# A change to a kernel

A Trainium2 kernel in raw Bass. Each change is traced through the code before it is run; then its result is given, and at the end why.

## The inputs

From the reference program:

~~~python
kernel_name = 'mk_flamingo_gated_d4_seqx_r4_73cd3e'
~~~

The reference program's inputs, by name, type and shape:

~~~text
x: float32 [16, 128, 256]
ctx_1024: float32 [16, 128, 256]
mask_BxSxS2_ik1: int32 [16, 128, 128]
g_xattn: float32 [4]
g_ffn: float32 [4]
L0_ffn_norm1_w: float32 [256]
L0_ffn_Wq: float32 [256, 256]
L0_ffn_Wk: float32 [256, 64]
L0_ffn_Wv: float32 [256, 64]
L0_ffn_Wo: float32 [256, 256]
L0_ffn_norm2_w: float32 [256]
L0_ffn_router_w: float32 [256, 8]
L0_ffn_router_b: float32 [8]
L0_ffn_W1: float32 [8, 256, 1024]
L0_ffn_b1: float32 [8, 1024]
L0_ffn_W2: float32 [8, 256, 1024]
L0_ffn_b2: float32 [8, 1024]
L0_ffn_W3: float32 [8, 1024, 256]
L0_ffn_b3: float32 [8, 256]
L1_xattn_Wq: float32 [256, 256]
L1_xattn_bq: float32 [256]
L1_xattn_Wk: float32 [256, 256]
L1_xattn_bk: float32 [256]
L1_xattn_Wv: float32 [256, 256]
L1_xattn_bv: float32 [256]
L1_xattn_Wo: float32 [256, 256]
L1_xattn_bo: float32 [256]
L1_ffn_sg_w: float32 [512, 256]
L1_ffn_su_w: float32 [512, 256]
L1_ffn_sd_w: float32 [256, 512]
L1_ffn_router_w: float32 [8, 256]
L1_ffn_routing_bias: float32 [8]
L1_ffn_wg: float32 [8, 512, 256]
L1_ffn_wu: float32 [8, 512, 256]
L1_ffn_wd: float32 [8, 256, 512]
L2_xattn_w_sim: float32 [768]
L2_xattn_b_sim: float32 [1]
L2_xattn_W_qv: float32 [1024, 256]
L2_xattn_b_qv: float32 [256]
L2_ffn_clip_x: float32 [1]
L2_ffn_clip_down: float32 [1]
L2_ffn_w_gate: float32 [704, 256]
L2_ffn_w_up: float32 [704, 256]
L2_ffn_w_down: float32 [256, 704]
L3_xattn_gamma: float32 [256]
L3_xattn_beta: float32 [256]
L3_ffn_Wg: float32 [4, 256]
L3_ffn_bg: float32 [4]
L3_ffn_Wi: float32 [1024, 256]
L3_ffn_Wo: float32 [256, 1024]
L3_ffn_A: float32 [4, 4, 256]
L3_ffn_B: float32 [4, 1024, 4]
~~~

## The kernel

This version passes the check below. Parts that the changes do not touch are left out, as marked.

~~~python
from contextlib import ExitStack
import numpy as np
import concourse.bass as bass
from concourse import mybir
ALU = mybir.AluOpType
ACT = mybir.ActivationFunctionType
AX = mybir.AxisListType.X
F32 = mybir.dt.float32
BF16 = mybir.dt.bfloat16
F32R = mybir.dt.float32r
I32 = mybir.dt.int32
U32 = mybir.dt.uint32
B, S, D = 16, 128, 256
P = 128
KD = D // P
T = B * S
NH, DH = 16, 16
NG = 4
LN_EPS = 1e-5
# ... lines 20 to 24 left out
NB = 8
# ... lines 26 to 28 left out
C_IDENT, C_DECAY, C_COS, C_SIN, C_CAUSAL, C_LESS, C_HEAD, C_IOTA, C_END = (
    0, 128, 256, 384, 512, 640, 768, 776, 792)
# ... lines 31 to 34 left out
    lag = t[None, :] - t[:, None]
# ... lines 36 to 47 left out
class Chain:
    def __init__(self, eng, sem):
        self.eng, self.sem, self.n = eng, sem, 0
    def step(self, ins):
        ins.then_inc(self.sem, 1)
        self.n += 1
    def wait(self):
        self.eng.wait_ge(self.sem, self.n)
def build(nc, I, out):
# ... lines 57 to 59 left out
    def sb_in(ctx, name, shape, dt=F32):
        return ctx.enter_context(nc.sbuf_tensor(name, shape, dt))
# ... lines 62 to 71 left out
    with top:
        X = sb_in(top, "X", [P, B, D])
        Z = sb_in(top, "Z", [P, B, D])
        CONST = sb_in(top, "CONST", [P, C_END])
        IDB = sb_in(top, "IDB", [P, P], BF16)
        GATES = sb_in(top, "GATES", [P, 8])
        STATS = sb_in(top, "STATS", [P, B, 6])
        MV = sb_in(top, "MV", [P, B, 2])
        RSTD = sb_in(top, "RSTD", [P, B])
        SMALL = sb_in(top, "SMALL", [P, 4, B])
        PS = top.enter_context(nc.psum_tensor("PS", [P, NB, BANK], F32))
        XS = nc.dram_tensor("rows_by_expert", (ROUTED * SLOTS, D), F32, kind="Internal").ap()
        YS = nc.dram_tensor("results_by_expert", (ROUTED * SLOTS, D), F32, kind="Internal").ap()
        ZT = None
# ... lines 86 to 89 left out
        IDENT = CONST[:, C_IDENT:C_IDENT + P]
# ... lines 91 to 95 left out
        CTX = sb_in(context, "CTX", [P, B, D])
        CTXT = sb_in(context, "CTXT", [P, KD, T])
        def stats(b, src):
            return nc.vector.bn_stats(STATS[:, b, :], src[:, b, :])
# ... lines 100 to 102 left out
            s_xs, s_gate, s_z0 = sem("x_stats"), sem("gates_done"), sem("zero_made")
# ... lines 104 to 119 left out
                def _(pool):
                    nc.gpsimd.memset(ZERO[:, :], 0.0).then_inc(s_z0, 1)
                @block.scalar
                def _(act):
                    act.wait_ge(s_const, 48)
                    nc.scalar.activation(GATES[:, :], GATES[:, :], ACT.Tanh).then_inc(s_gate, 1)
# ... lines 126 to 146 left out
        def layernorm(tag, rms=False, src=None, have_stats=False, turned=False, loads=()):
            src = X if src is None else src
            s_stats, s_var, s_sd, s_ok, s_zd, s_za, s_tr, s_td, s_ta, s_ld = (
                sem(f"{tag}_{n}") for n in ("stats", "var", "sd", "rstd", "z_dve", "z_act", "turned",
                                            "zt_dve", "zt_act", "loaded"))
# ... lines 152 to 155 left out
                def _(sp):
                    for dst, array in loads:
                        sp.dma_start(dst, array).then_inc(s_ld, 16)
                    if loads:
                        sp.wait_ge(s_ld, 16 * len(loads))
# ... lines 161 to 189 left out
                    def normalise(h):
                        for b in range(h * HB, (h + 1) * HB, 2):
                            nc.vector.tensor_scalar(Z[:, b, :], src[:, b, :], MV[:, b, 0:1], RSTD[:, b:b + 1],
                                                    ALU.subtract, ALU.mult).then_inc(s_zd, 1)
# ... lines 194 to 220 left out
                    def deviation(h):
                        act.wait_ge(s_var, h + 1)
                        nc.scalar.activation(SMALL[:, 1, half(h)], SMALL[:, 0, half(h)], ACT.Sqrt).then_inc(s_sd, 1)
# ... lines 224 to 246 left out
            s_tr, s_even, s_odd, s_ld = (sem(f"{tag}_{n}") for n in ("turned", "out_dve", "out_act", "loaded"))
# ... lines 248 to 251 left out
                def _(sp):
                    for tile, array in loads:
                        sp.dma_start(tile, array).then_inc(s_ld, 16)
                    if loads:
                        sp.wait_ge(s_ld, 16 * len(loads))
                @block.tensor
                def _(pe):
                    for i in range(pairs):
                        turn_pair(i, src, ident).then_inc(s_tr, 1)
                @block.vector
                def _(dve):
                    for i in range(0, pairs, 2):
                        dve.wait_ge(s_tr, i + 1)
                        nc.vector.tensor_copy(pair_target(dst, i), pair_bank(i, src.dtype)).then_inc(s_even, 1)
                @block.scalar
                def _(act):
                    for i in range(1, pairs, 2):
                        act.wait_ge(s_tr, i + 1)
                        nc.scalar.copy(pair_target(dst, i), pair_bank(i, src.dtype)).then_inc(s_odd, 1)
        def project(tag, W, sources, jobs_of, ones=None, loads=(), combine=None):
# ... lines 272 to 279 left out
                def _(sp):
                    for tile, array in loads:
                        sp.dma_start(tile, array).then_inc(s_ld, 16)
# ... lines 283 to 310 left out
                def _(act):
                    run = empties(act, "act", s_act)
                    for n in range(BLOCKS):
                        run(n)
# ... lines 315 to 331 left out
        def cols_job(src, at, dst, c, n, bias=None):
# ... lines 333 to 338 left out
        def values_job(src, at, V, heads, n, r, bias=None):
# ... lines 340 to 366 left out
                        def x_stats(j):
                            dve.wait_ge(s_x, j + 1)
                            for b in (2 * j, 2 * j + 1):
                                stats(b, X).then_inc(s_st, 1)
# ... lines 371 to 467 left out
                        def largest(h):
                            dve.wait_ge(s_s, h + 1)
                            nc.vector.tensor_reduce(NM[:, h % ER, :], both(h), AX, ALU.max, negate=True).then_inc(s_max, 1)
# ... lines 471 to 596 left out
                                def _(pe):
                                    for i in range(B // 2):
                                        pe.wait_ge(s_xr, 2 * (i // (B // 4) + 1))
                                        turn_pair(i, XR, IDENT).then_inc(s_tr, 1)
# ... lines 601 to 616 left out
        def rows_out(tag, W, srcT, empty, then, K=KD):
# ... lines 618 to 630 left out
                def _(dve):
                    for j in range(B):
                        dve.wait_ge(s_full, j + 1)
                        empty(j, PS[:, j % NB, :]).then_inc(s_empty, 1)
# ... lines 635 to 690 left out
                def _(pool):
                    pool.wait_ge(s_gb, 1)
                    for b in range(B):
                        nc.gpsimd.tensor_tensor(X[:, b, :], X[:, b, :], BIAS, ALU.add).then_inc(s_xb, 1)
                @block.vector
                def _(dve):
                    def x_stats(b):
                        dve.wait_ge(s_x, b + 1)
                        stats(b, X).then_inc(s_st, 1)
# ... lines 700 to 760 left out
                    def _(pool):
                        nc.gpsimd.iota(IOTA_T[:, :], pattern=[[1, expert_tiles]], base=0, channel_multiplier=0,
                                       allow_small_or_imprecise_dtypes=True).then_inc(s_iota, 1)
                        nc.gpsimd.memset(ONES[:, :], 1.0).then_inc(s_iota, 1)
# ... lines 765 to 895 left out
        def expert_tiles(tag, weights):
# ... lines 897 to 906 left out
            with ExitStack() as c:
                UH = sb_in(c, f"{tag}_UH", [P, RING, KD, 2, P], F32R)
                UL = sb_in(c, f"{tag}_UL", [P, RING, KD, 2, P], F32R)
                DH = sb_in(c, f"{tag}_DH", [P, RING, D], F32R)
# ... lines 911 to 1183 left out
            def x_stats(self, dve, b):
                dve.wait_ge(self.s_used, 2 * b + 2)
                stats(b, X).then_inc(self.s_st, 1)
# ... lines 1187 to 1199 left out
        def l0_moe():
# ... lines 1201 to 1203 left out
            with ExitStack() as c1:
                TE = sb_in(c1, "l0m_TE", [P, ROUTED], I32)
# ... lines 1206 to 1231 left out
                        def _(pe):
                            for i in range(B // 2):
                                pe.wait_ge(s_n, 2 * i + 2)
                                turn_pair(i, XN, IDENT).then_inc(s_tr, 1)
# ... lines 1236 to 1251 left out
                        def _(sp):
                            weights.first_tiles(sp)
                        @block.gpsimd
                        def _(pool):
                            scatter(pool, XN, SLOT, s_sc)
                        @block.vector
                        def _(dve):
                            nc.vector.scalar_tensor_tensor(out=X[:, :, :], in0=Z[:, :, :], scalar=GATES[:, 4:5],
                                                           in1=X[:, :, :], op0=ALU.mult, op1=ALU.add).then_inc(s_xh, 1)
# ... lines 1261 to 1264 left out
        def l1_moe():
            with ExitStack() as c:
                W12 = sb_in(c, "l1m_W12", [P, 2, B])
                SLOT = sb_in(c, "l1m_SLOT", [P, 2, B], U32)
                TE = sb_in(c, "l1m_TE", [P, ROUTED], I32)
# ... lines 1270 to 1289 left out
        class SharedExpert:
# ... lines 1291 to 1294 left out
            def run(self, tag, lo, hi, split=None, on_sp=None, on_pool=None, combine=None):
                UH, UL, DH, DL = self.UH, self.UL, self.DH, self.DL
# ... lines 1297 to 1316 left out
                        def _(sp):
                            if on_sp is not None:
                                on_sp(sp)
                        @block.gpsimd
                        def _(pool):
                            if on_pool is not None:
                                on_pool(pool)
# ... lines 1324 to 1440 left out
        def rows_softmax(tag, QT, extra_col, E, NMAX, mask=None, scale=1.0):
            with ExitStack() as c:
                RS = sb_in(c, f"{tag}_RS", [P, 2, B])
                LG = sb_in(c, f"{tag}_LG", [P, 4, S]) if mask else None
                s_s, s_max, s_exp, s_u, s_rec, s_e, s_m = (
                    sem(f"{tag}_{n}") for n in ("scores", "max", "exp", "extra", "recip", "softmax", "masked"))
                W = S + (1 if extra_col else 0)
                with nc.Block() as block:
                    @block.tensor
                    def _(pe):
                        for b in range(B):
                            if b >= 4:
                                pe.wait_ge(s_exp, b - 3)
                            tok = slice(b * S, (b + 1) * S)
# ... lines 1455 to 1461 left out
                            ins.then_inc(s_s, 1)
                    @block.vector
                    def _(dve):
                        for b in range(B):
                            dve.wait_ge(s_s, b + 1)
# ... lines 1467 to 1469 left out
                            if mask:
                                if b >= 4:
                                    dve.wait_ge(s_exp, b - 3)
# ... lines 1473 to 1479 left out
                            nc.vector.tensor_reduce(NMAX[:, b:b + 1], logits, AX, ALU.max,
                                                    negate=True).then_inc(s_max, 1)
                        dve.wait_ge(s_exp, B)
                        nc.vector.reciprocal(RS[:, 1, :], RS[:, 0, :]).then_inc(s_rec, 1)
                        dve.wait_ge(s_rec, 1)
# ... lines 1485 to 1489 left out
                    def _(act):
                        for b in range(B):
                            act.wait_ge(s_max, b + 1)
                            src = LG[:, b % 4, :] if mask else PS[:, b % 4, 0:S]
                            nc.scalar.activation(E[:, b, :], src, ACT.Exp, bias=NMAX[:, b:b + 1],
                                                 accum_out=RS[:, 0, b:b + 1]).then_inc(s_exp, 1)
        def turn_squares(tag, E, ET):
            s_tr, s_ev = sem(f"{tag}_turned"), sem(f"{tag}_copied")
            with nc.Block() as block:
                @block.tensor
                def _(pe):
                    for b in range(B):
                        ins = nc.tensor.transpose(PS[:, b // 4, (b % 4) * S:(b % 4 + 1) * S], E[:, b, :], IDENT)
                        if b % 4 == 3:
                            ins.then_inc(s_tr, 1)
                def copies(eng, par, copy):
                    for n in range(par, B // 4, 2):
                        eng.wait_ge(s_tr, n + 1)
                        copy(ET[:, 4 * n:4 * n + 4, :], PS[:, n, :].rearrange("p (b s) -> p b s", b=4)).then_inc(s_ev, 1)
                @block.vector
                def _(dve):
                    copies(dve, 0, nc.vector.tensor_copy)
# ... lines 1512 to 1659 stand in the diff
                def tmp(n, src):
                    return TMPQ[0:src.shape[0], n % 2, 0:src.shape[1]]
                @block.scalar
                def _(act):
                    for n, (src, ix) in enumerate(parts):
                        if n >= 2:
                            act.wait_ge(s_q, n - 1)
                        nc.scalar.activation(tmp(n, src), src, ACT.Identity, scale=inv_of(ix),
                                             bias=RND[0:src.shape[0], 0:1]).then_inc(s_r, 1)
                @block.vector
                def _(dve):
                    for n, (src, ix) in enumerate(parts):
                        dve.wait_ge(s_r, n + 1)
# ... lines 1673 to 1675 left out
                        nc.vector.tensor_scalar(dst_of(ix), tmp(n, src), -ROUND, None, ALU.add).then_inc(s_q, 1)
        def global_scale(tag, PM, OUT, clip):
            s_ar, s_st = sem(f"{tag}_largest"), sem(f"{tag}_steps")
            with nc.Block() as block:
                @block.gpsimd
                def _(pool):
                    nc.gpsimd.partition_all_reduce(OUT[:, 2:3], PM, P, bass.bass_isa.ReduceOp.max).then_inc(s_ar, 1)
# ... lines 1683 to 1690 left out
        def l2_ffn():
            FF = 704
            NC6 = -(-FF // P)
            rows_of = lambda ch: min(P, FF - ch * P)
            with ExitStack() as c:
# ... lines 1696 to 1701 left out
                FS = sb_in(c, "l2f_FS", [P, 2 * NC6])
# ... lines 1703 to 1708 left out
                with ExitStack() as c2:
# ... lines 1710 to 1718 left out
                    with nc.Block() as block:
                        @block.gpsimd
                        def _(pool):
                            nc.gpsimd.memset(ONES[:, :], 1.0).then_inc(s_one, 1)
                            nc.gpsimd.memset(RND[:, :], ROUND).then_inc(s_one, 1)
                        @block.scalar
                        def _(act):
                            nc.scalar.activation(CL[:, :], CL[:, :], ACT.Exp, scale=-1.0).then_inc(s_cl, 1)
# ... lines 1727 to 1762 left out
                    s_t, s_ev, s_dg, s_sd, s_fs = (sem(f"l2f_{n}") for n in ("w_turned", "w_copied", "diag", "sd", "fs"))
# ... lines 1764 to 1810 left out
                s_g, s_s, s_h, s_m, s_0 = (sem(f"l2f_{n}") for n in ("up", "silu", "hidden", "largest", "cleared"))
# ... lines 1812 to 1874 left out
                    def _(pool):
                        for b in range(B):
                            pool.wait_ge(s_t2, b + 1)
                            nc.gpsimd.tensor_tensor(X[:, b, :], X[:, b, :], T2(b), ALU.add).then_inc(s_x, 1)
# ... lines 1879 to 1929 left out
                    def _(act):
                        for b in range(B):
                            act.wait_ge(s_f, b + 1)
                            nc.scalar.copy(Y[:, b, :], PS[:, b % NB, 0:D]).then_inc(s_y, 1)
                    @block.vector
                    def _(dve):
                        for b in range(B):
                            dve.wait_ge(s_y, b + 1)
                            stats(b, Y).then_inc(s_ys, 1)
# ... lines 1939 to 1950 left out
                    def _(dve):
                        finish(dve, nc.vector, s_a, ON_POOL, B)
                    @block.gpsimd
                    def _(pool):
                        finish(pool, nc.gpsimd, s_b, 0, ON_POOL)
        def l3_ffn():
            FF, E4, RK = 1024, 4, 4
            NF = FF // P
            with ExitStack() as c:
# ... lines 1960 to 1966 left out
                with ExitStack() as c2:
                    WI = sb_in(c2, "l3f_WI", [P, KD, FF])
                    WO = sb_in(c2, "l3f_WO", [P, NF, D])
# ... lines 1970 to 2108 left out
                with nc.Block() as block:
                    @block.tensor
                    def _(pe):
# ... lines 2112 to 2125 left out
                        def second(u):
                            n, f = units[u]
                            pe.wait_ge(s_h1, u + 1)
                            nc.tensor.matmul(PS[:, u % 4, :], BMS[:, f * P:(f + 1) * P],
                                             LT[:, 1, n * BANK:(n + 1) * BANK], start=False, stop=True,
                                             skip_group_check=True).then_inc(s_p2, 1)
                        def down(u):
# ... lines 2133 to 2137 left out
                            for r in range(R):
                                for p, (h, w) in enumerate(((HH, WOH), (HH, WOL), (HL, WOH))):
                                    ins = nc.tensor.matmul(rows_bank(n, r), h[:, u % RING, r * P:(r + 1) * P],
                                                           w[:, f, :], start=(f == 0 and r % 2 == 0 and p == 0),
                                                           stop=(f == NF - 1 and r % 2 == 1 and p == 2),
                                                           skip_group_check=True)
# ... lines 2144 to 2216 left out
        def store():
            s_out = sem("out_stored")
            with nc.Block() as block:
                @block.sync
                def _(sp):
                    sp.dma_start(out.rearrange("b s d -> s b d"), X[:, :, :]).then_inc(s_out, 16)
                    sp.wait_ge(s_out, 16)
# ... lines 2224 to 2226 left out
        for n, steps in enumerate(layers):
# ... lines 2228 to 2234 left out
def kernel(**inputs):
# ... lines 2236 to 2242 left out
    arrays = {
# ... lines 2244 to 2259 left out
        e, _, _, ff = w.shape
        return w.reshape(e, KD, P, 2, ff).transpose(0, 2, 1, 3, 4)
    def down(w):
        e, ff, _ = w.shape
        return w.reshape(e, ff // P, P, D).transpose(0, 2, 1, 3)
    arrays["norm2_rows"] = rows(a["L0_ffn_norm2_w"])
    arrays["L0_ffn_router_w"] = a["L0_ffn_router_w"]
    arrays["l0_rb_rows"] = rows(a["L0_ffn_router_b"])
    arrays["l0_up"] = up(a["L0_ffn_W1"], a["L0_ffn_W2"])
    arrays["l0_down"] = down(a["L0_ffn_W3"])
    arrays["l0_b12"] = _np.stack([a["L0_ffn_b1"], a["L0_ffn_b2"]], 1).reshape(8, 2, 8, P).transpose(0, 3, 1, 2)
    arrays["l0_b3_rows"] = _np.broadcast_to(a["L0_ffn_b3"][:, None, :], (8, P, D))
    t = lambda w: w.transpose(0, 2, 1)
    arrays["l1_up"] = up(t(a["L1_ffn_wg"]), t(a["L1_ffn_wu"]))
    arrays["l1_down"] = down(t(a["L1_ffn_wd"]))
    arrays["l1_shared_up"] = up(a["L1_ffn_sg_w"].T[None], a["L1_ffn_su_w"].T[None])[0]
    arrays["l1_shared_down"] = down(a["L1_ffn_sd_w"].T[None])[0]
# ... lines 2277 to 2282 stand in the diff
    arrays["l2_clip_rows"] = rows(_np.concatenate([a["L2_ffn_clip_x"], a["L2_ffn_clip_down"]]))
    wrap = lambda w: _np.concatenate([w, w[:-w.shape[0] % P]], 0)
    arrays["l2_up_rows"] = _np.concatenate([wrap(a["L2_ffn_w_gate"]), wrap(a["L2_ffn_w_up"])], 0)
    arrays["L2_ffn_w_down"] = a["L2_ffn_w_down"]
    arrays["mask"] = a["mask_BxSxS2_ik1"]
    arrays["l3_gb_rows"] = _np.stack([rows(a["L3_xattn_gamma"]), rows(a["L3_xattn_beta"])], axis=1)
    arrays["l3_ga"] = _np.concatenate([a["L3_ffn_Wg"].T, a["L3_ffn_A"].reshape(16, D).T], axis=1)
    arrays["l3_bm"] = _np.pad(_np.stack([a["L3_ffn_B"].transpose(0, 2, 1).reshape(16, 1024)] * 3),
                              ((0, 0), (0, 16), (0, 0))).reshape(96, 1024)[:80]
    arrays["l3_bg_rows"] = rows(a["L3_ffn_bg"])
    arrays["l3_wi_t"] = a["L3_ffn_Wi"].T
    arrays["l3_wo_t"] = a["L3_ffn_Wo"].T
# ... lines 2295 to 2306 left out
~~~

## The check

Each version is built for the chip and then run in the instruction-level simulator with its race detector on. The run must end, and the outputs must be finite and agree with the reference within bounds. A version can fail by a data race, a semaphore race, a deadlock, NaN or inf, wrong values, a read of memory that it has not written, or a refusal by the build. The simulator fills memory that was never written with NaN and refuses most reads of bytes that still belong to an earlier tile.

## Change 1, to the kernel above

~~~diff
--- before.py
+++ after.py
@@ -1512,148 +1512,325 @@
                 @block.scalar
                 def _(act):
                     copies(act, 1, nc.scalar.copy)
+        def row_scales(c, s_var, lo, hi):
+            for b in range(lo, hi):
+                c.step(nc.vector.bn_aggr(MV[:, b, :], STATS[:, b, :]))
+            c.wait()
+            nc.vector.tensor_scalar(SMALL[:, 0, lo:hi], MV[:, lo:hi, 1], LN_EPS, None, ALU.add).then_inc(s_var, 1)
+        def row_factors(dve, c, s_sd, nth, s_ok, lo, hi):
+            dve.wait_ge(s_sd, nth)
+            c.step(nc.vector.reciprocal(RSTD[:, lo:hi], SMALL[:, 1, lo:hi]))
+            c.wait()
+            nc.vector.scalar_tensor_tensor(out=SMALL[:, 2, lo:hi], in0=MV[:, lo:hi, 0], scalar=-1.0,
+                                           in1=RSTD[:, lo:hi], op0=ALU.mult, op1=ALU.mult).then_inc(s_ok, 1)
         def l2_attention():
+            HEAD = 4
+            LAG = 10
+            GROUP = 4
             with ExitStack() as c:
                 new_zt(c)
                 WC = sb_in(c, "l2a_WC", [P, 3, KD])
+                W1 = sb_in(c, "l2a_W1", [P, KD, GROUP, GROUP])
                 BS = sb_in(c, "l2a_BS", [P, 1])
                 WQ = sb_in(c, "l2a_WQ", [P, 4 * KD, D])
                 BQ = sb_in(c, "l2a_BQ", [P, D])
                 ZW = sb_in(c, "l2a_ZW", [P, KD, T])
                 E = sb_in(c, "l2a_E", [P, B, S])
                 ET = sb_in(c, "l2a_ET", [P, B, S])
-                QH = sb_in(c, "l2a_QH", [P, KD, T])
                 CQ = sb_in(c, "l2a_CQ", [P, KD, T])
+                CW = sb_in(c, "l2a_CW", [P, B, D])
+                WB = sb_in(c, "l2a_WB", [P, 4, KD, D])
                 NM = sb_in(c, "l2a_NM", [P, B])
-                U = sb_in(c, "l2a_U", [P, B])
-                MF = sb_in(c, "l2a_MF", [P, 2, B])
-                BT = sb_in(c, "l2a_BT", [B, S])
-                BR = sb_in(c, "l2a_BR", [B, 4])
+                RS = sb_in(c, "l2a_RS", [P, 2, B])
+                MF = sb_in(c, "l2a_MF", [P, B])
+                BT = sb_in(c, "l2a_BT", [GROUP, 2, S])
+                BR = sb_in(c, "l2a_BR", [GROUP, B // GROUP, 4])
                 BA = sb_in(c, "l2a_BA", [P, B])
                 HC = sb_in(c, "l2a_HC", [P, KD, B])
-                layernorm("l2a_ln", have_stats=True, turned=True, loads=[
-                    (WC[:, :, :], I["l2_wsim_cols"]), (BS[:, :], I["l2_bsim_rows"]), (BQ[:, :], I["l2_bqv_rows"]),
-                    (WQ[:, :, :], I["L2_xattn_W_qv"].rearrange("(k p) n -> p k n", p=P))])
-                s_zw = sem("l2a_zw")
+                names_ = ("loaded", "steps", "var", "sd", "rstd", "z_dve", "z_act", "ctx_w", "ctx_w_copied", "turned",
+                          "zt", "zw", "scores", "max", "exp", "recip", "scaled", "e_turned", "et", "hq", "cq",
+                          "best", "best_turned", "best_max", "best_exp", "best_recip", "best_scaled", "batt_turned", "batt",
+                          "bar", "hc", "wb", "out", "x", "gated_bias", "xb", "stats")
+                (s_ld, s_st, s_var, s_sd, s_ok, s_zd, s_za, s_g, s_gc, s_tr, s_zt, s_zw, s_s, s_max, s_exp, s_rec,
+                 s_sc, s_etr, s_et, s_hq, s_cq, s_mf, s_mt, s_bm, s_be, s_brec, s_bs, s_bt, s_ba, s_bar, s_hc, s_wb,
+                 s_o, s_x, s_gb, s_xb, s_xst) = (sem(f"l2a_{n}") for n in names_)
+                tok = lambda b: slice(b * S, (b + 1) * S)
+                zbank = lambda b: PS[:, b % 2, 0:KD * S].rearrange("p (k s) -> p k s", k=KD)
+                sbank = PS[:, 2, 0:S]
+                small = PS[:, 3, :]
+                ebank = PS[:, 4, 0:S]
+                hbank = PS[:, 5, 0:KD * S].rearrange("p (k s) -> p k s", k=KD)
+                obank = lambda b: PS[:, 6 + b % 2, 0:D]
+                STEPS = B + LAG + 1
+                at_step = lambda t, lag: (t - lag) // GROUP if t >= lag and (t - lag) % GROUP == 0 and (t - lag) // GROUP < B // GROUP else None
+                def normalised(eng, b):
+                    eng.wait_ge(s_za if b % 2 else s_zd, b // 2 + 1)
                 with nc.Block() as block:
+                    @block.sync
+                    def _(sp):
+                        for tile, array in ((WC[:, :, :], I["l2_wsim_cols"]), (W1[:, :, :, :], I["l2_w1_columns"]),
+                                            (BS[:, :], I["l2_bsim_rows"]), (BQ[:, :], I["l2_bqv_rows"]),
+                                            (WQ[:, :, :], I["L2_xattn_W_qv"].rearrange("(k p) n -> p k n", p=P))):
+                            sp.dma_start(tile, array).then_inc(s_ld, 16)
+                    @block.tensor
+                    def _(pe):
+                        def context_product(b):
+                            if b >= 2:
+                                pe.wait_ge(s_gc, b - 1)
+                            for k in range(KD):
+                                ins = nc.tensor.matmul(obank(b), CTXT[:, k, tok(b)], WQ[:, KD + k, :],
+                                                       start=(k == 0), stop=(k == KD - 1))
+                            ins.then_inc(s_g, 1)
+                        def turn(b):
+                            normalised(pe, b)
+                            if b >= 2:
+                                pe.wait_ge(s_zt, b - 1)
+                            for k in range(KD):
+                                ins = nc.tensor.transpose(zbank(b)[:, k, :], Z[:, b, k * P:(k + 1) * P], IDENT)
+                            ins.then_inc(s_tr, 1)
+                        def scores(b):
+                            pe.wait_ge(s_zw, 2 * b + 2)
+                            if b >= 1:
+                                pe.wait_ge(s_exp, b)
+                            for k in range(KD):
+                                ins = nc.tensor.matmul(sbank, ZW[:, k, tok(b)], CTXT[:, k, tok(b)],
+                                                       start=(k == 0), stop=(k == KD - 1))
+                            ins.then_inc(s_s, 1)
+                        def turn_e(b):
+                            pe.wait_ge(s_sc, b + 1)
+                            if b >= 1:
+                                pe.wait_ge(s_et, b)
+                            nc.tensor.transpose(ebank, E[:, b, :], IDENT).then_inc(s_etr, 1)
+                        def queries(b):
+                            pe.wait_ge(s_et, b + 1)
+                            if b >= 1:
+                                pe.wait_ge(s_cq, b)
+                            for k in range(KD):
+                                ins = nc.tensor.matmul(hbank[:, k, :], CTX[:, b, k * P:(k + 1) * P], ET[:, b, :],
+                                                       start=True, stop=True, skip_group_check=True)
+                            ins.then_inc(s_hq, 1)
+                        def best_rows(g):
+                            pe.wait_ge(s_mf, g + 1)
+                            pe.wait_ge(s_zt, GROUP * (g + 1))
+                            if g >= 1:
+                                pe.wait_ge(s_hc, g)
+                            nc.tensor.matmul(small[0:GROUP, 0:S], MF[:, GROUP * g:GROUP * (g + 1)], IDENT,
+                                             start=True, stop=False)
+                            for j in range(GROUP):
+                                for k in range(KD):
+                                    ins = nc.tensor.matmul(small[0:GROUP, 0:S], W1[:, k, j, :], ZT[:, k, tok(GROUP * g + j)],
+                                                           start=False, stop=(j == GROUP - 1 and k == KD - 1))
+                            ins.then_inc(s_mt, 1)
+                        def turn_batt(g):
+                            pe.wait_ge(s_bs, g + 1)
+                            nc.tensor.transpose(small[:, 0:GROUP], BT[:, g % 2, :],
+                                                CONST[0:GROUP, C_IDENT:C_IDENT + GROUP]).then_inc(s_bt, 1)
+                        def context_mean(g):
+                            pe.wait_ge(s_ba, g + 1)
+                            for j in range(GROUP):
+                                b = GROUP * g + j
+                                for k in range(KD):
+                                    ins = nc.tensor.matmul(small[:, k * GROUP + j:k * GROUP + j + 1],
+                                                           Z[:, b, k * P:(k + 1) * P], BA[:, b:b + 1],
+                                                           start=True, stop=True, skip_group_check=True)
+                            ins.then_inc(s_bar, 1)
+                        def out_rows(b):
+                            pe.wait_ge(s_gc, B)
+                            if b >= 2:
+                                pe.wait_ge(s_x, b - 1)
+                            pe.wait_ge(s_cq, b + 1)
+                            for k in range(KD):
+                                nc.tensor.matmul(obank(b), CQ[:, k, tok(b)], WQ[:, 2 * KD + k, :],
+                                                 start=(k == 0), stop=False)
+                            nc.tensor.matmul(obank(b), ET[:, b, :], CW[:, b, :], start=False, stop=False)
+                            pe.wait_ge(s_wb, KD * (b + 1))
+                            for k in range(KD):
+                                ins = nc.tensor.matmul(obank(b), ZT[:, k, tok(b)], WB[:, b % 4, k, :],
+                                                       start=False, stop=(k == KD - 1))
+                            ins.then_inc(s_o, 1)
+                        pe.wait_ge(s_ld, 80)
+                        made = 0
+                        for n in range(3):
+                            context_product(made)
+                            made += 1
+                        for t in range(STEPS):
+                            if t < B:
+                                turn(t)
+                            for n in range(2):
+                                if made < B:
+                                    context_product(made)
+                                    made += 1
+                            if 1 <= t <= B:
+                                scores(t - 1)
+                            if at_step(t, GROUP + 1) is not None:
+                                best_rows(at_step(t, GROUP + 1))
+                            if at_step(t, GROUP + 3) is not None:
+                                turn_batt(at_step(t, GROUP + 3))
+                            if at_step(t, GROUP + 4) is not None:
+                                context_mean(at_step(t, GROUP + 4))
+                            if 3 <= t < B + 3:
+                                turn_e(t - 3)
+                            if 4 <= t < B + 4:
+                                queries(t - 4)
+                            if LAG <= t < B + LAG:
+                                out_rows(t - LAG)
+                    @block.gpsimd
+                    def _(pool):
+                        def bias(b):
+                            if b == 0:
+                                pool.wait_ge(s_gb, 1)
+                            normalised(pool, b)
+                            nc.gpsimd.tensor_tensor(X[:, b, :], X[:, b, :], BQ[:, :], ALU.add).then_inc(s_xb, 1)
+                        def weights(b):
+                            pool.wait_ge(s_hc, b // GROUP + 1)
+                            if b >= 4:
+                                pool.wait_ge(s_o, b - 3)
+                            for k in range(KD):
+                                nc.gpsimd.tensor_scalar(WB[:, b % 4, k, :], WQ[:, 3 * KD + k, :], HC[:, k, b:b + 1], None,
+                                                        ALU.mult).then_inc(s_st, 1)
+                            for k in range(KD):
+                                pool.wait_ge(s_st, KD * b + k + 1)
+                                nc.gpsimd.tensor_tensor(WB[:, b % 4, k, :], WB[:, b % 4, k, :], WQ[:, k, :],
+                                                        ALU.add).then_inc(s_wb, 1)
+                        for t in range(B + GROUP + 4):
+                            if t < B:
+                                bias(t)
+                            if t >= GROUP + 4:
+                                weights(t - GROUP - 4)
+                    @block.scalar
+                    def _(act):
+                        def deviation(n, lo, hi):
+                            act.wait_ge(s_var, n)
+                            nc.scalar.activation(SMALL[:, 1, lo:hi], SMALL[:, 0, lo:hi], ACT.Sqrt).then_inc(s_sd, 1)
+                        def normalise(b):
+                            act.wait_ge(s_ok, 1 if b < HEAD else 2)
+                            nc.scalar.activation(Z[:, b, :], X[:, b, :], ACT.Identity, bias=SMALL[:, 2, b:b + 1],
+                                                 scale=RSTD[:, b:b + 1]).then_inc(s_za, 1)
+                        def weighted(b):
+                            act.wait_ge(s_zt, b + 1)
+                            for k in range(KD):
+                                nc.scalar.activation(ZW[:, k, tok(b)], ZT[:, k, tok(b)], ACT.Identity,
+                                                     bias=WC[:, 1, k:k + 1], scale=WC[:, 2, k:k + 1]).then_inc(s_zw, 1)
+                        def exponential(b):
+                            act.wait_ge(s_max, b + 1)
+                            nc.scalar.activation(E[:, b, :], sbank, ACT.Exp, bias=NM[:, b:b + 1],
+                                                 accum_out=RS[:, 0, b:b + 1]).then_inc(s_exp, 1)
+                        def scale(b):
+                            act.wait_ge(s_rec, b + 1)
+                            nc.scalar.mul(E[:, b, :], E[:, b, :], RS[:, 1, b:b + 1]).then_inc(s_sc, 1)
+                        def copy_e(b):
+                            act.wait_ge(s_etr, b + 1)
+                            nc.scalar.copy(ET[:, b, :], ebank).then_inc(s_et, 1)
+                        def copy_context(b):
+                            act.wait_ge(s_g, b + 1)
+                            nc.scalar.copy(CW[:, b, :], obank(b)).then_inc(s_gc, 1)
+                        def batt(g):
+                            act.wait_ge(s_bm, g + 1)
+                            if g >= 2:
+                                act.wait_ge(s_bt, g - 1)
+                            nc.scalar.activation(BT[:, g % 2, :], small[0:GROUP, 0:S], ACT.Exp, bias=BR[:, g, 0:1],
+                                                 accum_out=BR[:, g, 1:2]).then_inc(s_be, 1)
+                        act.wait_ge(s_ld, 80)
+                        deviation(1, 0, HEAD)
+                        deviation(2, HEAD, B)
+                        normalise(1)
+                        copied = 0
+                        for t in range(STEPS):
+                            if t < B:
+                                weighted(t)
+                            if 1 <= t <= B:
+                                exponential(t - 1)
+                            if 2 <= t < B + 2:
+                                scale(t - 2)
+                            if 3 <= t < B + 3:
+                                copy_e(t - 3)
+                            if at_step(t, GROUP + 1) is not None:
+                                batt(at_step(t, GROUP + 1))
+                            if t % 2 and t + 2 < B:
+                                normalise(t + 2)
+                            for n in range(2 + (t == 0)):
+                                if copied < B:
+                                    copy_context(copied)
+                                    copied += 1
                     @block.vector
                     def _(dve):
-                        nc.vector.tensor_scalar(ZW[:, 0, :], ZT[:, 0, :], WC[:, 2, 0:1], WC[:, 1, 0:1],
-                                                ALU.mult, ALU.add).then_inc(s_zw, 1)
-                    @block.scalar
-                    def _(act):
-                        nc.scalar.activation(ZW[:, 1, :], ZT[:, 1, :], ACT.Identity, bias=WC[:, 1, 1:2],
-                                             scale=WC[:, 2, 1:2]).then_inc(s_zw, 1)
-                rows_softmax("l2a_s", ZW, (WC[:, 0, :].rearrange("p (k o) -> p k o", o=1), U), E, NM)
-                turn_squares("l2a_e", E, ET)
-                s_q, s_a, s_d = sem("l2a_q"), sem("l2a_q_act"), sem("l2a_q_dve")
-                s_st, s_pe, s_ex, s_zc = sem("l2a_steps"), sem("l2a_pe"), sem("l2a_batt_exp"), sem("l2a_zc_dve")
-                QB = 4
-                with nc.Block() as block:
-                    def bank(b):
-                        return PS[:, b % QB, 0:KD * S].rearrange("p (k s) -> p k s", k=KD)
-                    @block.tensor
-                    def _(pe):
-                        def q(lo, hi):
-                            for b in range(lo, hi):
-                                if b >= QB:
-                                    pe.wait_ge(s_a, b - QB + 1)
-                                for k in range(KD):
-                                    ins = nc.tensor.matmul(bank(b)[:, k, :], CTX[:, b, k * P:(k + 1) * P], ET[:, b, :],
-                                                           start=True, stop=True, skip_group_check=True)
-                                ins.then_inc(s_q, 1)
-                        pe.wait_ge(s_st, 2)
-                        nc.tensor.transpose(PS[0:B, 4, 0:S], MF[:, 1, :], IDENT).then_inc(s_pe, 1)
-                        q(0, 4)
-                        pe.wait_ge(s_st, 5)
-                        nc.tensor.transpose(PS[:, 5, 0:B], BT[:, :], CONST[0:B, C_IDENT:C_IDENT + B]).then_inc(s_pe, 1)
-                        q(4, 6)
-                        pe.wait_ge(s_st, 6)
-                        for k in range(KD):
-                            for b in range(B):
-                                ins = nc.tensor.matmul(PS[:, 6, k * B + b:k * B + b + 1], Z[:, b, k * P:(k + 1) * P],
-                                                       BA[:, b:b + 1], start=True, stop=True, skip_group_check=True)
-                        ins.then_inc(s_pe, 1)
-                        q(6, B)
-                    @block.scalar
-                    def _(act):
-                        def q(lo, hi):
-                            for b in range(lo, hi):
-                                act.wait_ge(s_q, b + 1)
-                                nc.scalar.copy(QH[:, :, b * S:(b + 1) * S], bank(b)).then_inc(s_a, 1)
-                        act.wait_ge(s_st, 3)
-                        nc.scalar.activation(BT[:, :], PS[0:B, 4, 0:S], ACT.Exp, bias=BR[:, 0:1],
-                                             accum_out=BR[:, 1:2]).then_inc(s_ex, 1)
-                        q(0, 8)
-                        act.wait_ge(s_st, 7)
-                        for b in range(B):
-                            nc.scalar.mul(ZW[:, 1, b * S:(b + 1) * S], ZT[:, 1, b * S:(b + 1) * S],
-                                          HC[:, 1, b:b + 1]).then_inc(s_ex, 1)
-                            if b % 2 == 0:
-                                q(8 + b // 2, 9 + b // 2)
-                    @block.vector
-                    def _(dve):
-                        def cq(lo, hi):
-                            for b in range(lo, hi):
-                                dve.wait_ge(s_a, b + 1)
-                                nc.vector.tensor_tensor(CQ[:, :, b * S:(b + 1) * S], QH[:, :, b * S:(b + 1) * S],
-                                                        ZT[:, :, b * S:(b + 1) * S], ALU.mult).then_inc(s_d, 1)
-                        ch = Chain(dve, s_st)
-                        ch.step(nc.vector.tensor_tensor(MF[:, 0, :], U[:, :], NM[:, :], ALU.subtract))
-                        ch.wait()
-                        ch.step(nc.vector.tensor_scalar(MF[:, 1, :], MF[:, 0, :], BS[:, 0:1], None, ALU.add))
-                        dve.wait_ge(s_pe, 1)
-                        ch.step(nc.vector.tensor_reduce(BR[:, 0:1], PS[0:B, 4, 0:S], AX, ALU.max, negate=True))
-                        dve.wait_ge(s_ex, 1)
-                        ch.step(nc.vector.reciprocal(BR[:, 2:3], BR[:, 1:2]))
-                        ch.wait()
-                        ch.step(nc.vector.tensor_scalar(BT[:, :], BT[:, :], BR[:, 2:3], None, ALU.mult))
-                        cq(0, 2)
-                        dve.wait_ge(s_pe, 2)
-                        ch.step(nc.vector.tensor_copy(BA[:, :], PS[:, 5, 0:B]))
-                        cq(2, 4)
-                        dve.wait_ge(s_pe, 3)
-                        ch.step(nc.vector.tensor_copy(HC[:, :, :], PS[:, 6, 0:KD * B].rearrange("p (k b) -> p k b", k=KD)))
-                        ch.wait()
-                        for b in range(B):
-                            nc.vector.tensor_scalar(ZW[:, 0, b * S:(b + 1) * S], ZT[:, 0, b * S:(b + 1) * S],
-                                                    HC[:, 0, b:b + 1], None, ALU.mult).then_inc(s_zc, 1)
-                        cq(4, B)
-                out_product("l2a_o", (ZT, QH, CQ, ZW), WQ, BQ[:, :], 2)
-        def out_product(tag, feats, W, BIAS, gate):
-            NT = len(feats)
-            s_full, s_x, s_gb, s_xb, s_st = (
-                sem(f"{tag}_{n}") for n in ("out", "out_added", "gated_bias", "bias_added", "stats"))
-            with nc.Block() as block:
-                @block.tensor
-                def _(pe):
-                    for b in range(B):
-                        if b >= NB:
-                            pe.wait_ge(s_x, b - NB + 1)
-                        for n in range(NT):
-                            for k in range(KD):
-                                ins = nc.tensor.matmul(PS[:, b % NB, 0:D], feats[n][:, k, b * S:(b + 1) * S],
-                                                       W[:, n * KD + k, :], start=(n == 0 and k == 0),
-                                                       stop=(n == NT - 1 and k == KD - 1))
-                        ins.then_inc(s_full, 1)
-                @block.gpsimd
-                def _(pool):
-                    pool.wait_ge(s_gb, 1)
-                    for b in range(B):
-                        nc.gpsimd.tensor_tensor(X[:, b, :], X[:, b, :], BIAS, ALU.add).then_inc(s_xb, 1)
-                @block.vector
-                def _(dve):
-                    nc.vector.tensor_scalar(BIAS, BIAS, GATES[:, gate:gate + 1], None, ALU.mult).then_inc(s_gb, 1)
-                    for b in range(B + 1):
-                        if b < B:
+                        ch = Chain(dve, sem("l2a_dve_steps"))
+                        def normalise(b):
+                            nc.vector.tensor_scalar(Z[:, b, :], X[:, b, :], MV[:, b, 0:1], RSTD[:, b:b + 1],
+                                                    ALU.subtract, ALU.mult).then_inc(s_zd, 1)
+                        def columns(b):
+                            dve.wait_ge(s_tr, b + 1)
+                            nc.vector.tensor_copy(ZT[:, :, tok(b)], zbank(b)).then_inc(s_zt, 1)
+                        def largest(b):
+                            dve.wait_ge(s_s, b + 1)
+                            nc.vector.tensor_reduce(NM[:, b:b + 1], sbank, AX, ALU.max, negate=True).then_inc(s_max, 1)
+                        def recip(b):
+                            dve.wait_ge(s_exp, b + 1)
+                            nc.vector.reciprocal(RS[:, 1, b:b + 1], RS[:, 0, b:b + 1]).then_inc(s_rec, 1)
+                        def products(b):
+                            dve.wait_ge(s_hq, b + 1)
+                            nc.vector.tensor_tensor(CQ[:, :, tok(b)], hbank, ZT[:, :, tok(b)], ALU.mult).then_inc(s_cq, 1)
+                        def best(g):
+                            dve.wait_ge(s_max, GROUP * (g + 1))
+                            nc.vector.tensor_scalar(MF[:, GROUP * g:GROUP * (g + 1)], NM[:, GROUP * g:GROUP * (g + 1)],
+                                                    -1.0, BS[:, 0:1], ALU.mult, ALU.add).then_inc(s_mf, 1)
+                        def batt_max(g):
+                            dve.wait_ge(s_mt, g + 1)
+                            nc.vector.tensor_reduce(BR[:, g, 0:1], small[0:GROUP, 0:S], AX, ALU.max,
+                                                    negate=True).then_inc(s_bm, 1)
+                        def batt_scale(g):
+                            dve.wait_ge(s_be, g + 1)
+                            nc.vector.reciprocal(BR[:, g, 2:3], BR[:, g, 1:2]).then_inc(s_brec, 1)
+                            dve.wait_ge(s_brec, g + 1)
+                            nc.vector.tensor_scalar(BT[:, g % 2, :], BT[:, g % 2, :], BR[:, g, 2:3], None,
+                                                    ALU.mult).then_inc(s_bs, 1)
+                        def batt_copy(g):
+                            dve.wait_ge(s_bt, g + 1)
+                            nc.vector.tensor_copy(BA[:, GROUP * g:GROUP * (g + 1)], small[:, 0:GROUP]).then_inc(s_ba, 1)
+                        def mean_copy(g):
+                            dve.wait_ge(s_bar, g + 1)
+                            nc.vector.tensor_copy(HC[:, :, GROUP * g:GROUP * (g + 1)],
+                                                  small[:, 0:KD * GROUP].rearrange("p (k j) -> p k j", k=KD)).then_inc(s_hc, 1)
+                        def add(b):
                             dve.wait_ge(s_xb, b + 1)
-                            dve.wait_ge(s_full, b + 1)
-                            nc.vector.scalar_tensor_tensor(out=X[:, b, :], in0=PS[:, b % NB, 0:D],
-                                                           scalar=GATES[:, gate:gate + 1], in1=X[:, b, :],
-                                                           op0=ALU.mult, op1=ALU.add).then_inc(s_x, 1)
-                        if b >= 1:
-                            dve.wait_ge(s_x, b)
-                            stats(b - 1, X).then_inc(s_st, 1)
+                            dve.wait_ge(s_o, b + 1)
+                            nc.vector.scalar_tensor_tensor(out=X[:, b, :], in0=obank(b), scalar=GATES[:, 2:3],
+                                                           in1=X[:, b, :], op0=ALU.mult, op1=ALU.add).then_inc(s_x, 1)
+                        def x_stats(b):
+                            dve.wait_ge(s_x, b + 1)
+                            stats(b, X).then_inc(s_xst, 1)
+                        row_scales(ch, s_var, 0, HEAD)
+                        row_scales(ch, s_var, HEAD, B)
+                        row_factors(dve, ch, s_sd, 1, s_ok, 0, HEAD)
+                        normalise(0)
+                        row_factors(dve, ch, s_sd, 2, s_ok, HEAD, B)
+                        dve.wait_ge(s_ld, 80)
+                        nc.vector.tensor_scalar(BQ[:, :], BQ[:, :], GATES[:, 2:3], None, ALU.mult).then_inc(s_gb, 1)
+                        for t in range(STEPS):
+                            if t % 2 == 0 and t + 2 < B:
+                                normalise(t + 2)
+                            if t < B:
+                                columns(t)
+                            if 1 <= t <= B:
+                                largest(t - 1)
+                            if at_step(t, GROUP) is not None:
+                                best(at_step(t, GROUP))
+                            if at_step(t, GROUP + 1) is not None:
+                                batt_max(at_step(t, GROUP + 1))
+                            if at_step(t, GROUP + 2) is not None:
+                                batt_scale(at_step(t, GROUP + 2))
+                            if at_step(t, GROUP + 3) is not None:
+                                batt_copy(at_step(t, GROUP + 3))
+                            if at_step(t, GROUP + 4) is not None:
+                                mean_copy(at_step(t, GROUP + 4))
+                            if 2 <= t < B + 2:
+                                recip(t - 2)
+                            if 4 <= t < B + 4:
+                                products(t - 4)
+                            if LAG <= t < B + LAG:
+                                add(t - LAG)
+                            if LAG + 1 <= t < B + LAG + 1:
+                                x_stats(t - LAG - 1)
         def quantise(tag, parts, inv_of, dst_of, TMPQ):
             s_r, s_c, s_q = sem(f"{tag}_rounded"), sem(f"{tag}_clipped"), sem(f"{tag}_whole")
             with nc.Block() as block:
@@ -2277,6 +2454,8 @@
     arrays["l1_rw_t"] = a["L1_ffn_router_w"].T
     arrays["l1_rb_rows"] = rows(a["L1_ffn_routing_bias"])
     arrays["l2_wsim_cols"] = a["L2_xattn_w_sim"].reshape(3, KD, P).transpose(2, 0, 1)
+    w1 = a["L2_xattn_w_sim"][:D].reshape(KD, P).T
+    arrays["l2_w1_columns"] = _np.stack([_np.pad(w1[:, :, None], ((0, 0), (0, 0), (j, 3 - j))) for j in range(4)], axis=2)
     arrays["l2_bsim_rows"] = rows(a["L2_xattn_b_sim"])
     arrays["l2_bqv_rows"] = rows(a["L2_xattn_b_qv"])
     arrays["L2_xattn_W_qv"] = a["L2_xattn_W_qv"]
~~~

### Trace

1. The diff by hunk.
 - New helpers `row_scales` and `row_factors`: MV, STATS, SMALL rows 0 to 2, RSTD.
 - `l2_attention`: new tiles W1, CW, WB, RS; MF, BT and BR reshaped; QH and U gone. 37 semaphores are made from `names_`.
 - One Block replaces `layernorm`, the ZW block, `rows_softmax`, `turn_squares`, the Q block and `out_product`. PSUM: banks 0 and 1 `zbank`, 2 `sbank`, 3 `small`, 4 `ebank`, 5 `hbank`, 6 and 7 `obank`.
 - `out_product` is deleted.
 - Host: `l2_w1_columns` added.

2. Helpers. `row_scales` runs bn_aggr through `c.step`, then `c.wait()`, then the tensor_scalar increments s_var. The calls (0, 4) and (4, 16) give s_var = 2, matching `deviation(1, 0, HEAD)` and `deviation(2, HEAD, B)`. `row_factors` waits s_sd 1 then 2, and waits for its reciprocal before using RSTD. `normalise(0)` on DVE therefore reads RSTD already waited for. Closed by `c.wait()`.

3. Semaphores and tiles. The name list counts 21 up to "cq", 29 up to "batt", 37 at "stats"; the tuple counts 21 to s_cq, 32 to s_wb, 37 to s_xst. They agree. Space: QH (16 KiB) leaves; CW (2048·2·4 = 16 KiB) and WB (4·2·256·4 = 8 KiB) come. The visible large tiles are X, Z, CTX, CTXT, ZW, CQ, CW at 16 KiB each, ZT presumably the same, E, ET, WQ, WB at 8 KiB, and about 5 KiB of smaller ones: roughly 165 KiB. The Trainium skill's SBUF page gives about 208 KiB usable, so this part has room.

4. Host array. `w1` is [128, 2]; the pad makes [128, 2, 4] with the column at place j; the stack on axis 2 gives [128, 2, 4, 4]. W1 is `[P, KD, GROUP, GROUP]`. Five loads give s_ld = 80, as the waits ask. No disagreement.

5. PE before its loop. After `pe.wait_ge(s_ld, 80)` the lines are:
 `for n in range(3): context_product(made)`.
 - context_product(0): bank 6, no wait, s_g = 1.
 - context_product(1): bank 7, no wait, s_g = 2.
 - context_product(2): bank 6 again, and `if b >= 2: pe.wait_ge(s_gc, b - 1)` asks s_gc ≥ 1.
 Question: can s_gc reach 1 while PE stands here, with `turn(0)` not yet issued?

6. Who raises s_gc. Only `copy_context`: `nc.scalar.copy(CW[:, b, :], obank(b)).then_inc(s_gc, 1)`. On the scalar engine it is called only inside the t loop, at the end of each trip. The ACT stream runs: s_ld 80, deviation(1), deviation(2), normalise(1), then t = 0: `weighted(0)`, none of the other guarded calls (1 <= 0, 2 <= 0, 3 <= 0 are false, `at_step(0, 5)` is None, `t % 2` is 0), then three `copy_context`. So weighted(0) stands in front of copy_context(0).

7. What weighted(0) needs. `act.wait_ge(s_zt, b + 1)` asks s_zt ≥ 1. The sole incrementer is DVE `columns`: `dve.wait_ge(s_tr, b + 1)` then the copy with `.then_inc(s_zt, 1)`. columns(0) asks s_tr ≥ 1. The sole incrementer of s_tr is PE `turn`, and turn(0) is the first call in PE's `for t in range(STEPS)`, after the three context products of step 5.

8. The cycle, with values. PE waits s_gc ≥ 1 (value 0) before context_product(2). ACT waits s_zt ≥ 1 (value 0) before weighted(0). DVE, after `row_factors`, normalise(0), the BQ scaling and at t = 0 normalise(2), waits s_tr ≥ 1 (value 0) in columns(0). PE raises s_tr only after passing its own wait. Could another engine break it? Pool runs bias(0), bias(1), bias(2) on s_gb, s_zd and s_za, then needs s_za ≥ 2, from normalise(3) in ACT's trip t = 1; it raises s_xb only. Could PE reordering help? The tensor engine page allows only LDWEIGHTS to be pulled ahead, with matmuls kept in program order, and a transpose is a matmul. The semaphores start at 0 here, so no leftover value helps. Nothing closes the suspicion: all four engines stop for ever.

9. Does anything earlier fail in the run? Accesses before the stall: ACT normalise(1) waits s_ok 1; pool `bias` waits `normalised` before overwriting X[:, b, :], so the Z reads of X are finished; BQ is scaled before pool reads it, by s_gb. WQ and CTXT feed the two products after s_ld 80. SMALL[:, 1, lo:hi] is written on ACT and read on DVE after s_sd. These are ordered.

10. Could the build refuse first? Pool `tensor_scalar` and `tensor_tensor` touch SBUF only (WB, WQ, HC, X, BQ). Each matmul output stays within one bank: `hbank` 256 columns, `obank` 256, `small` up to 128. `small[0:GROUP, ...]` starts at partition 0, and `CONST[0:GROUP, ...]` matches the four partitions of BT. Whether an unseen part still calls `out_product` cannot be told; the only printed call was the one removed.

11. Remaining places. Bank 3 is passed around: best_rows waits s_hc g, batt_max waits s_mt, batt waits s_bm, turn_batt waits s_bs, batt_copy waits s_bt, context_mean waits s_ba, mean_copy waits s_bar. That chain is sound. `sbank` is guarded by s_exp, `ebank` by s_et, `hbank` by s_cq. In out_rows, s_gc 16 covers banks 6 and 7 for b = 0 and 1, and s_x b − 1 the later ones. BT slot reuse is guarded by `s_bt`. No further fault is needed.

12. Weighing. The circular wait PE (s_gc) → ACT (s_zt) → DVE (s_tr) → PE arises on every schedule, in the opening steps of the new block, because three products are issued ahead of `turn(0)` though `obank` has two banks. No refusal or race was found ahead of it. The forecast is a deadlock.

Verdict before the run: it deadlocks (chance of passing: 3 in 100).

### Result

The version deadlocked.

~~~text
DeadlockException: Deadlock detected!
simulate(): machine quiescent with 76 timeline(s) still parked — deadlock:
  core 0 I-11552: parked on SemWait { wait: SyncWait { sync_type: semaphore, id: 111, ant_name: Some("l2a_ctx_w_copied"), wait_mode: sem_ge_imm, wait_value: Some(1), wait_reg: None }, receive_overhead_ns: 29 }
  core 0 I-12071: parked on SemWait { wait: SyncWait { sync_type: semaphore, id: 109, ant_name: Some("l2a_z_act"), wait_mode: sem_ge_imm, wait_value: Some(2), wait_reg: None }, receive_overhead_ns: 35 }
[cut]
~~~

## Trying a fix

Steps 5 to 8 found it: I-11552 is PE's wait in context_product(2), `l2a_ctx_w_copied` ≥ 1; I-12071 fits Pool's bias(3), `l2a_z_act` ≥ 2. The list is cut. The repair must issue turn(0) first and keep products within the copies ACT can finish.

~~~diff
--- before.py
+++ after.py
@@ -1650,8 +1650,6 @@
                             ins.then_inc(s_o, 1)
                         pe.wait_ge(s_ld, 80)
-                        made = 0
-                        for n in range(3):
-                            context_product(made)
-                            made += 1
+                        context_product(0)
+                        made = 1
                         for t in range(STEPS):
                             if t < B:
~~~

Two leading products would still jam at t = 1: context_product(5) needs s_gc 4, but copy 3 follows exponential(0), which needs scores(0) behind that product. With one, trip t ends at product 2t + 2, needing s_gc 2t + 1, exactly ACT's total after trip t − 1. ACT's three copies at t = 0 match three products. Later waits recount forward. The remaining risk is a race or wrong value the deadlock hid; space is unchanged. Chance of passing: 85 in 100.

The patched version passed the check.

The pass confirms that the cycle is gone; the patched version was not run on a chip. The patch cures the fault and gives up two of three leading products. "must issue turn(0) first" is false: `context_product(0)` still precedes it, and copying earlier on ACT breaks this cycle too. "exactly ACT's total after trip t − 1" holds from t = 1; at t = 0 the wait is met by that trip's first copy. No other place needs mending.

## Why change 1 failed

The deciding rule comes from the code: each of three in-order streams waits for a step that stands behind another's wait. A product that returns to a bank can be issued only where the copy freeing that bank does not stand behind a later step of the product's own engine.

Before the change `out_product` ran in its own Block, after the stages that fed it, and cycled through eight banks. Its `scalar_tensor_tensor` steps needed nothing from PE beyond the product they read.

The tensor engine page lets only LDWEIGHTS move ahead while matmuls keep program order, so a chip would hang too.

The trace in hindsight. The forecast was right. Steps 5 to 8 decided it and hold. The 37 names, s_ld = 80 and the large tile sizes of step 3 recount correctly.

Step 3's "about 5 KiB of smaller ones" is low: the printed small tiles come to nearly 7 KiB per partition, which leaves its conclusion about room unchanged.

Step 3 assumed ZT's size, which is not printed. Step 10 left open whether an unseen part still calls `out_product`; the run reached the simulator, so the build did not refuse. Step 11's lines lay beyond the stall. The patched version keeps them, and its pass supports them under the simulator only.

The trace stopped at the first cycle and did not ask how many leading products the later trips could bear. The count in the forecast of the try, not the trace, showed that two would be too many with ACT's order left as it was.

To carry over. When stages are merged into one block with products issued ahead of the loop, compare that head start with the number of PSUM banks, and check, on the first trips as well as before the loop, that the release of each reused bank does not stand, in another engine's stream, behind a wait that needs, directly or through further engines, a later step of the blocked engine.
